# A change to a kernel

A Trainium2 kernel in raw Bass. Each change is traced through the code before it is run; then its result is given, and at the end why.

## The inputs

The reference program's inputs, by name, type and shape:

~~~text
L0_attn_u: float32 [4, 1024, 256]
L0_attn_log_neg_real: float32 [64]
L0_attn_imag: float32 [64]
L0_attn_B_mat: float32 [64, 256]
L0_attn_C_mat: float32 [256, 64]
L0_attn_D: float32 [256]
L0_attn_gamma: float32 [256]
L0_attn_beta: float32 [256]
L0_ffn_gate_w: float32 [64, 256]
L0_ffn_gate_bias: float32 [64]
L0_ffn_eg_w: float32 [64, 128, 256]
L0_ffn_eu_w: float32 [64, 128, 256]
L0_ffn_ed_w: float32 [64, 256, 128]
L0_ffn_sg_w: float32 [256, 256]
L0_ffn_su_w: float32 [256, 256]
L0_ffn_sd_w: float32 [256, 256]
L1_attn_Wq: float32 [256, 1024]
L1_attn_bq: float32 [1024]
L1_attn_Wk: float32 [256, 1024]
L1_attn_bk: float32 [1024]
L1_attn_Wv: float32 [256, 1024]
L1_attn_bv: float32 [1024]
L1_attn_Wo: float32 [1024, 256]
L1_attn_bo: float32 [256]
L1_ffn_w_gate: int32 [768, 256]
L1_ffn_w_up: int32 [768, 256]
L1_ffn_w_down: int32 [256, 768]
~~~

## The kernel

This version passes the check below. Parts that the changes do not touch are left out, as marked.

~~~python
import math
from contextlib import ExitStack
import concourse.bass as bass
from concourse import mybir
ALU = mybir.AluOpType
ACT = mybir.ActivationFunctionType
AX = mybir.AxisListType
F32 = mybir.dt.float32
BF16 = mybir.dt.bfloat16
I32 = mybir.dt.int32
P = 128
BATCH, SEQ, D = 4, 1024, 256
T = BATCH * SEQ
NT = T // P
DC = D // P
NS = 64
E, GROUPS, TOPG, TOPK = 64, 8, 4, 6
# ... lines 18 to 23 left out
STREAM = 32
FILLS, ZERO_ROW = 16, 4 * ROW
H, C = 16, 64
# ... lines 27 to 35 left out
def view(ap, dims, offset=0):
    return bass.AP(tensor=ap.tensor, offset=ap.offset + offset, ap=[list(ap.ap[0])] + [list(d) for d in dims])
def wait(eng, sem, value):
    if isinstance(value, int) and value <= 0:
        return
    eng.wait_ge(sem, value)
def settle(eng, sem):
    eng.sem_inc(sem, 1)
class Chain:
    def __init__(self, eng, sem):
        self.eng, self.sem, self.n = eng, sem, 0
# ... lines 47 to 57 left out
    def sb(self, name, shape, dt=F32):
        return self.ctx.enter_context(self.nc.sbuf_tensor(f"{self.tag}_{name}", shape, dt))
    def ps(self, name, shape=(P, 512), dt=F32):
        return self.ctx.enter_context(self.nc.psum_tensor(f"{self.tag}_{name}", list(shape), dt))
    def sem(self, name):
        return self.ctx.enter_context(self.nc.semaphore(f"{self.tag}_{name}"))
def tokens(ap):
    return ap.rearrange("(n p) d -> p n d", p=P)
def make_constants(nc, a, k):
    k.ident = a.sb("ident", [P, P])
    k.before = a.sb("before", [P, P])
# ... lines 69 to 106 left out
def normalise_and_route(nc, k, io, scratch):
    with ExitStack() as ctx:
# ... lines 109 to 114 left out
        sel, key, top8 = a.sb("sel", [P, E, NT]), k.key, k.top8
# ... lines 116 to 127 left out
        turned, evacuated, logit_done, score_done, zeroed = (
            a.sem(s) for s in ("turned", "evac", "logit", "score", "zeroed"))
# ... lines 130 to 138 left out
        with nc.Block(no_gpsimd_drain=True) as block:
# ... lines 140 to 198 left out
            def _(pe):
# ... lines 200 to 207 left out
                for n in range(NT + 2):
                    if n < NT:
                        pe.wait_ge(xn_done, n + 1)
                        wait(pe, evacuated, n - 3)
                        for c in range(DC):
                            ins = nc.tensor.transpose(turn[n % 4][:, c, :], k.xn[:, n, c * P:(c + 1) * P], k.ident[:])
# ... lines 214 to 329 left out
def fetch_weights(k, io, sp, i, j):
    at = i + j * STREAM
    rows = io["experts"].rearrange("(e p) d -> p e d", p=P)
    fetch = sp.value_load(k.fetch[0:1, at:at + 1], min_val=0, max_val=2 * E - 1)
    sp.dma_start(k.w[j][:].unsqueeze(1), rows[:, bass.ds(fetch // 2, 1), :], cond=fetch % 2).then_inc(k.w_in[j], 16)
def recurrence_and_shared(nc, k, io, scratch):
    with ExitStack() as ctx:
# ... lines 337 to 360 left out
        HALF = SEQ // 512
        pair = lambda x, p: x[:, 2 * p:2 * p + 2, :].rearrange("p n d -> p (n d)")
        with nc.Block(no_gpsimd_drain=True) as block:
# ... lines 364 to 496 left out
            def _(pe):
                pe.wait_ge(w_in, W_ALL)
                def states_in(b):
                    for h in range(HALF):
                        n = b * HALF + h
                        wait(pe, z_free, n - 1)
                        for c in range(DC):
                            ins = nc.tensor.matmul(z[h][:], bT[:, c, :], k.xnT[:, 4 * n:4 * n + 4, c, :],
                                                   start=(c == 0), stop=(c == DC - 1))
                        ins.then_inc(z_done, 1)
                def outputs(b):
                    pe.wait_ge(hs_done, b + 1)
                    pe.wait_ge(diag_done, DC)
                    for p in range(4 * b, 4 * b + 4):
                        wait(pe, u_done, p - 1)
                        for i in range(2):
# ... lines 513 to 515 left out
                            for h in range(DC):
                                ins = nc.tensor.matmul(y[p % 2][:, i * D + h * P:i * D + (h + 1) * P], k.xnT[:, n, h, :],
                                                       diag[:, h, :], start=False, stop=(h == DC - 1),
                                                       skip_group_check=True)
                        ins.then_inc(y_done, 1)
                def up(q):
                    for i in range(NSH):
                        n = q * NSH + i
                        wait(pe, sh_done, n)
                        for dst, w in ((ups, suT), (gps, sgT)):
                            for c in range(DC):
                                ins = nc.tensor.matmul(dst[:], w[:, c, i * P:(i + 1) * P],
# ... lines 528 to 530 left out
                def down(q):
                    pe.wait_ge(sh_done, NSH * (q + 1))
                    for p in range(2 * q, 2 * q + 2):
                        wait(pe, sy_free, p - 1)
                        for u in range(2):
# ... lines 536 to 539 left out
                            ins = nc.tensor.matmul(out, k.ones[0:1, :], beta[0:1, :], start=False, stop=True,
                                                   skip_group_check=True)
# ... lines 542 to 556 left out
def routed_experts(nc, k, io, scratch):
    RING, HALF_RING = SLOT_BLOCKS // STREAM, SLOT_BLOCKS // STREAM // 2
    TURNS = STREAM
    with ExitStack() as ctx:
# ... lines 561 to 563 left out
        xT = [a.sb(f"xT{j}", [P, DC, P]) for j in range(RING)]
# ... lines 565 to 569 left out
        row = [a.sb(f"row{u}", [P, RING], I32) for u in range(2)]
# ... lines 571 to 575 left out
        turned, xT_ready, gu_done, gate_ready, hid_ready, y_done, y_ready = (
            a.sem(s) for s in ("turned", "xT", "gu", "gate", "hid", "y_done", "y_ready"))
# ... lines 578 to 582 left out
        x_in, y_out = ([a.sem(f"{s}{j}") for j in range(RING)] for s in ("x_in", "y_out"))
# ... lines 584 to 589 left out
        with nc.Block(no_gpsimd_drain=True) as block:
# ... lines 591 to 611 left out
            def _(pe):
                def turn(j, i):
                    pe.wait_ge(x_in[j], i * 16 + 16)
                    wait(pe, xT_ready, done(i, j) - 2)
                    for c in range(DC):
                        ins = nc.tensor.transpose(tr[j % 2][:, c, :], xr[:, j, c * P:(c + 1) * P], k.ident[:])
                    ins.then_inc(turned, 1)
                def up(j, i):
# ... lines 620 to 622 left out
                    for s in range(2):
                        for c in range(DC):
                            ins = nc.tensor.matmul(gu[j % 2][:, s, :], w[j][:, (2 * s + c) * P:(2 * s + c + 1) * P],
# ... lines 626 to 669 left out
            def _(dve):
# ... lines 671 to 727 left out
                def turn(i, u):
                    for j in range(RING):
                        dve.wait_ge(turned, done(i, j))
                        wait(dve, gu_done, done(i, j) - RING)
                        nc.vector.tensor_copy(xT[j][:], tr[j % 2][:]).then_inc(xT_ready, 1)
# ... lines 733 to 758 left out
            def _(sp):
                x_rows = scratch["slot_x"].rearrange("(b p) d -> p b d", p=P)
                def load_x(i, j):
                    wait(sp, turned, done(i, j) - RING)
# ... lines 763 to 792 left out
def combine(nc, k, io, scratch):
    with ExitStack() as ctx:
        a = Alloc(nc, ctx, "cmb")
        RING, TURN_RING, GROUP, LATE, DIAG = 5, 4, 4, 2, 5
# ... lines 797 to 801 left out
        xT = a.sb("xT", [P, TURN_RING, DC, P])
# ... lines 803 to 806 left out
        first_done, diag_ready, acc_done, summed, moments, pow_done, xn_done, turned, evacuated = (
            a.sem(s) for s in ("first", "diag", "acc", "summed", "moments", "pow", "xn", "turned", "evac"))
        x2_done, x2_out, bo_in, w_in, dequant = (a.sem(s) for s in ("x2", "x2_out", "bo_in", "w_in", "dequant"))
# ... lines 810 to 813 left out
        with nc.Block(no_gpsimd_drain=True) as block:
            @block.gpsimd
            def _(pool):
                c = Chain(pool, pool_step)
                for g in range(NT // GROUP):
                    pool.wait_ge(moments, (g + 1) * GROUP)
# ... lines 820 to 823 left out
            def _(dve):
# ... lines 825 to 861 left out
                def normalise(g):
                    dve.wait_ge(pow_done, g + 1)
                    for n in range(g * GROUP, (g + 1) * GROUP):
                        v.tensor_scalar(k.xn[:, n, 0:D], k.x[:, n, :], mv[:, n, 0:1], rstd[:, n:n + 1],
                                        ALU.subtract, ALU.mult).then_inc(xn_done, 1)
                    dve.wait_ge(xn_done, (g + 1) * GROUP)
                    dve.wait_ge(bo_in, 16)
                    v.tensor_tensor(k.x[:, members(g), :], k.x[:, members(g), :],
                                    view(bo[:], [[0, GROUP], [1, D]]), ALU.add).then_inc(x2_done, 1)
# ... lines 871 to 890 left out
            def _(pe):
                for n in range(NT + AFTER):
                    if n < NT:
# ... lines 894 to 896 left out
                        for j in range(DIAG):
                            ins = nc.tensor.matmul(acc[n % 2][:, 0:D], diag[n % 4][:, j, :], y[n % RING][:, j, :],
                                                   start=(j == 0), stop=(j == DIAG - 1))
                        ins.then_inc(acc_done, 1)
                    if n >= AFTER:
# ... lines 902 to 904 left out
                        for c in range(DC):
                            ins = nc.tensor.transpose(tr[i % 2][:, c, :], k.xn[:, i, c * P:(c + 1) * P], k.ident[:])
                        ins.then_inc(turned, 1)
            @block.scalar
            def _(act):
                def weigh(n):
                    wait(act, acc_done, n - 3)
                    for j in range(DIAG):
                        ins = nc.scalar.activation(diag[n % 4][:, j, :], k.ident[:], ACT.Copy,
                                                   scale=k.choice_w[:, j, n:n + 1])
                    ins.then_inc(diag_ready, 1)
                weigh(0)
                weigh(1)
                for n in range(NT + AFTER):
                    if n + 2 < NT:
                        weigh(n + 2)
                    if n >= AFTER:
                        i = n - AFTER
                        act.wait_ge(turned, i + 1)
                        wait(act, xT_out[i % TURN_RING], 16 * (i // TURN_RING))
                        nc.scalar.copy(xT[:, i % TURN_RING], tr[i % 2][:]).then_inc(evacuated, 1)
# ... lines 926 to 929 left out
            def _(sp):
# ... lines 931 to 934 left out
                def store(g):
                    sp.wait_ge(x2_done, g + 1)
                    sp.dma_start(tokens(scratch["x2"])[:, members(g), :], k.x[:, members(g), :]).then_inc(x2_out, 16)
                for n in range(RING):
                    load(n)
                sp.dma_start(bo[:], io["bo"].partition_broadcast(P)).then_inc(bo_in, 16)
# ... lines 941 to 943 left out
                def load_stage(i):
                    name, c = (("wgT", DC), ("wuT", DC), ("wdT", HT))[i]
                    sp.dma_start(stage[i][:].rearrange("p (c n) -> p c n", c=c),
                                 io[name].rearrange("(c p) n -> p c n", p=P)).then_inc(stage_in, 16)
                BIAS, STAGE, WO = {5: 0, 6: 1, 7: 2}, {9: 0, 11: 1, 13: 2}, 16
                for n in range(RING, NT):
# ... lines 950 to 954 left out
                    if n == WO:
                        sp.dma_start(k.wo[:], io["Wo"].rearrange("(c p) n -> p c n", p=P)).then_inc(w_in, 16)
                    if n % GROUP == 0 and n >= 3 * GROUP:
                        store(n // GROUP - 3)
                for g in range(NT // GROUP - 3, NT // GROUP):
                    store(g)
                sp.wait_ge(evacuated, NT)
                sp.dma_start(scratch["xT"][NT], xT[:, TURN_RING - 1].rearrange("p c t -> p (c t)")
                             ).then_inc(xT_out[TURN_RING - 1], 16)
                sp.wait_ge(x2_out, 16 * NT // GROUP)
# ... lines 965 to 967 left out
                    sp.wait_ge(xT_out[j], 16 * (NT // TURN_RING + (j == TURN_RING - 1)))
RANGE = C // 2
# ... lines 970 to 987 stand in the diff
EXP_AND_LN = "natural_log_exp_and_others"
def attention_and_ffn(nc, k, io, scratch):
    with ExitStack() as ctx:
        a = Alloc(nc, ctx, "at")
        wqkv, bias, part_rows, wo, wgT, wuT, wdT = k.wqkv, k.bias, k.part_rows, k.wo, k.wgT, k.wuT, k.wdT
# ... lines 993 to 1002 stand in the diff
        log_den, inv = (a.sb(s, [P, NB * P]) for s in ("log_den", "inv"))
        inv2 = log_den
# ... lines 1005 to 1016 stand in the diff
        kp_ready, vp_ready, mult_done, sub_done, exp_done, pv_done = (
            a.sem(s) for s in ("kp", "vp", "mult", "sub", "exp", "pv"))
        num_done, den_done, log_done, inv_ready, newton = (
            a.sem(s) for s in ("num_done", "den_done", "log_done", "inv_ready", "newton"))
        silu_done, hid_done, acc_done, y_ready, settled, zeroed = (
            a.sem(s) for s in ("silu", "hid", "acc", "y_ready", "settled", "zeroed"))
# ... lines 1023 to 1027 left out
                    tile(i * BODY + (FIRST + j), j % 2)
        def first(t):
            return isinstance(t, int) and t == 0
# ... lines 1031 to 1060 stand in the diff
            return nc.vector.tensor_tensor(out, other, keys, ALU.mult)
        with nc.Block() as block:
            @block.sync
            def _(sp):
                def load(t, u):
                    if not isinstance(t, int) or t >= 2:
                        sp.wait_ge(work_done, work_use(t - 2, "U2"))
                        settle(sp, settled)
# ... lines 1069 to 1081 stand in the diff
                    if not first(t):
                        finish(t - 1)
                load(0, 0)
                tile_loop(sp, tile)
                finish(NT - 1)
                sp.wait_ge(y_out, 16 * NT)
            @block.gpsimd
# ... lines 1089 to 1096 stand in the diff
                        nc.gpsimd.tensor_tensor(rows(m[h], FRONT), turned(k_top), rows(m[h], FRONT), ALU.mult).then_inc(max_step, 1)
                    elif step == 1:
# ... lines 1099 to 1111 stand in the diff
                            pool.wait_ge(max_step, t * 6 + (3 + 3 * unit_of(c)))
                        pool.wait_ge(mult_done, count(t, c))
                        nc.gpsimd.tensor_tensor(part(s_slot, c), part(s_slot, c), by_query(m[unit_of(c)][:], c),
                                                ALU.subtract).then_inc(sub_done, 1)
                        if c in MAXIMA_HERE:
                            maxima(t, 1, MAXIMA_HERE[c])
                        if c in MAXIMA_NEXT:
# ... lines 1119 to 1124 stand in the diff
                for t in pv_slot + s_slot:
# ... lines 1126 to 1131 stand in the diff
            def _(act):
# ... lines 1133 to 1152 stand in the diff
                    nc.scalar.copy(vv[:], source[:]).then_inc(v_out, 1)
                def keep_up(t, r, use):
                    act.wait_ge(work_done, use)
                    wait(act, hid_done, t)
# ... lines 1157 to 1167 stand in the diff
                    act.wait_ge(den_done, count(t, NCH - 1 if h else NTRI - 1))
                    wait(act, newton, n * 3)
                    nc.scalar.activation(log_den[:], den[h][:], ACT.Ln).then_inc(log_done, 1)
                    act.wait_ge(log_done, n + 1)
                    nc.scalar.activation(inv[:], log_den[:], ACT.Exp, scale=-1.0).then_inc(inv_ready, 1)
                def silu(t):
                    act.wait_ge(up_out, t * NUP + NUP)
# ... lines 1175 to 1184 stand in the diff
                        act.wait_ge(sub_done, count(t, c))
                        nc.scalar.activation(part(s_slot, c), part(s_slot, c), ACT.Exp, scale=C ** -0.5
                                             ).then_inc(exp_done, 1)
# ... lines 1188 to 1194 stand in the diff
                            reciprocal(t, 0)
                        if c == KEEP_V1:
                            keep_v(t * 2 + 1, work_use(t, "V1"))
                        if c in KEEP_UP:
                            r = KEEP_UP[c]
                            keep_up(t, r, work_use(t, f"U{r}"))
                        if c == SILU:
                            silu(t)
                        if c in KEEP_K:
# ... lines 1204 to 1209 stand in the diff
                            show_k(t, u, 1)
                        if c == SHOW_K_NEXT:
                            show_k(t + 1, 1 - u, 0)
                nc.scalar.preload_act_table_set(EXP_AND_LN)
                keep_k(0, 0, 0)
# ... lines 1215 to 1220 stand in the diff
            @block.vector
            def _(dve):
                v = nc.vector
# ... lines 1224 to 1240 stand in the diff
                    if step == 0:
                        dve.wait_ge(work_done, use)
                        wait(dve, max_step, t * 6)
                        v.tensor_tensor_scan(k_top[:, cols], flat(keep_max), source[:], 0.0, ALU.add, ALU.max
                                             ).then_inc(scanned, 1)
                    else:
                        v.tensor_tensor_scan(k_low[:, cols], flat(keep_min), source[:], 0.0, ALU.add, ALU.min
                                             ).then_inc(scanned, 1)
                def divide(t, h, step):
                    n = t * 2 + h
                    if step == 0:
                        dve.wait_ge(inv_ready, n + 1)
                        v.tensor_tensor(den[h][:], den[h][:], inv[:], ALU.mult).then_inc(newton, 1)
                    elif step == 1:
                        dve.wait_ge(newton, n * 3 + 1)
                        v.scalar_tensor_tensor(out=inv2[:], in0=den[h][:], scalar=2.0, in1=inv[:],
                                               op0=ALU.subtract, op1=ALU.mult).then_inc(newton, 1)
                    else:
                        dve.wait_ge(newton, n * 3 + 2)
                        dve.wait_ge(num_done, count(t, NCH - 1 if h else NTRI - 1))
                        wait(dve, acc_done, t)
                        v.scalar_tensor_tensor(out=attnT[:, NB * h:NB * h + NB, :].rearrange("p c t -> p (c t)"),
                                               in0=num[h][:], scalar=-1.0, in1=inv2[:], op0=ALU.mult, op1=ALU.mult
                                               ).then_inc(newton, 1)
# ... lines 1265 to 1274 stand in the diff
                    for c in range(NCH):
                        if not AHEAD < c <= BACK:
                            products(t, c)
                        if AHEAD <= c < BACK:
                            products(t, c + 1)
                        if c >= LAG:
# ... lines 1281 to 1286 stand in the diff
                        if c in DIVIDE_PAST and not first(t):
                            divide(t - 1, 1, DIVIDE_PAST[c])
                        if c in DIVIDE_HERE:
                            divide(t, 0, DIVIDE_HERE[c])
                        if c == OUTPUT and not first(t):
                            output(t - 1)
                for half in range(2):
                    for step in range(2):
                        scan(0, half, step, half + 1, source=(work, first_k)[half])
                dve.wait_ge(padded, 4)
                tile_loop(dve, tile)
                for c in range(NCH - LAG, NCH):
                    times_v(NT - 1, c)
                for step in range(3):
                    divide(NT - 1, 1, step)
# ... lines 1302 to 1313 stand in the diff
                        for h in range(2):
                            tile = 2 * r + h
                            for c in range(DC):
                                ins = nc.tensor.matmul(work[:, (2 * s + h) * P:(2 * s + h + 1) * P],
                                                       w[:, c, tile * P:(tile + 1) * P], xT[u][:, c, :],
# ... lines 1319 to 1334 stand in the diff
                        wait(pe, newton, t * 6 + (3 * h - 4))
                    pe.wait_ge(exp_done, count(t, c))
                    sum_rows(den[h], s_slot, c).then_inc(den_done, 1)
                def sum_num(t, c):
                    h = unit_of(c)
                    if c in (0, NTRI):
                        wait(pe, newton, t * 6 + (3 * h - 3))
                    pe.wait_ge(pv_done, count(t, c))
                    sum_rows(num[h], pv_slot, c).then_inc(num_done, 1)
                def down(t, step):
                    if step == 0:
                        pe.wait_ge(hid_done, t + 1)
                        wait(pe, y_ready, t)
                    if step < 3:
                        for i in (2 * step, 2 * step + 1):
                            nc.tensor.matmul(misc[:, 0:D], hid[:, i // 2, i % 2, :], wdT[:, i, :], start=(i == 0),
# ... lines 1351 to 1354 left out
                    for i in (2 * step - 6, 2 * step - 5):
                        ins = nc.tensor.matmul(misc[:, 0:D], attnT[:, i, :], wo[:, i, :], start=False,
# ... lines 1357 to 1363 stand in the diff
                        up(u, 0)
                    elif c == 4:
                        pe.wait_ge(up_out, t * NUP + 1)
                        project(t + 1, 1 - u, 1, 0)
                    elif c == 8:
                        pe.wait_ge(k_out, t * 2 + 3)
                        project(t + 1, 1 - u, 1, 1)
# ... lines 1371 to 1391 stand in the diff
                        prepare(t, u, c)
                        if c:
# ... lines 1394 to 1399 stand in the diff
                            down(t, DOWN_HERE[c])
                project(0, 0, 1, 0)
                project(0, 0, 1, 1, into=first_k)
# ... lines 1403 to 1416 stand in the diff
def lay_out_shared(k, a):
    first = {"xnT": (NT, D), "bT": (DC, P), "cT": (D,), "sgT": (DC, NSH * P), "suT": (DC, NSH * P), "sdT": (NSH, D),
             "beta": (D,), "zeros": (ZERO_ROW,), "bu": (2, SEQ), "gamma": (D,)}
    last = {"wq": (DC, HC), "wk": (DC, HC), "wv": (DC, HC), "wo": (HC // P, D), "wgT": (DC, HID), "wuT": (DC, HID),
            "wdT": (HT, D), "keep_max": (H // 2, C), "keep_min": (H // 2, C)}
    sizes = lambda table: sum(math.prod(shape) for shape in table.values())
    region = a.sb("region", [P, max(sizes(first), sizes(last))])
    def carve(table):
        parts, at = [], 0
        for shape in table.values():
            part = region[:, at:at + math.prod(shape)]
# ... lines 1428 to 1433 left out
    k.wqkv = [wq, wk, wv]
    k.bias, k.part_rows = a.sb("bias", [P, 3, HC], BF16), a.sb("part_rows", [P, P], BF16)
# ... lines 1436 to 1444 left out
            k.slot = b.sb("slot", [P, NT, 8], I32)
# ... lines 1446 to 1461 left out
def kernel(**inputs):
# ... lines 1463 to 1488 left out
    io = {n: nc.dram_tensor(n, v.shape, mybir.dt.from_np(v.dtype), kind="ExternalInput").ap()
          for n, v in arrays.items()}
    io["out"] = nc.dram_tensor("out", (T, D), F32, kind="ExternalOutput").ap()
# ... lines 1492 to 1497 left out
~~~

## The check

Each version is built for the chip and then run in the instruction-level simulator with its race detector on. The run must end, and the outputs must be finite and agree with the reference within bounds. A version can fail by a data race, a semaphore race, a deadlock, NaN or inf, wrong values, a read of memory that it has not written, or a refusal by the build. The simulator fills memory that was never written with NaN and refuses most reads of bytes that still belong to an earlier tile. The race detector takes semaphore waits and drains, with what follows from them, as order. Queue order serves between TensorE's matmuls and transposes, except in the row-tile case below; on another engine it does not order a compute instruction's write after an earlier compute instruction's read, whatever the distance. It also counts as data races, when nothing orders them, two engines on one PSUM bank and 32-partition quadrant, reads included; two matmuls from different row tiles of one tiling mode into one bank and quadrant; and two Pool instructions in which different Q7 cores both read or both write the same 16 partitions, the cores being counted from each operand's start partition. A wait on an engine's compute instruction covers its earlier compute instructions. Most reads of SBUF or PSUM bytes last written under another tensor's name are refused, padding included.

## Change 1, to the kernel above

~~~diff
--- before.py
+++ after.py
@@ -970,18 +970,27 @@
 HALF = RANGE * H
 BLK = 8
 NB = RANGE // BLK
-ROWS = 4
-FRONT = (ROWS - 1) * H
-QL = FRONT + HALF
-FULL, TAIL = ROWS * HALF, 64
+TOP = BLK
+SHORT = RANGE - TOP
+REST = SHORT * H
+AW = TOP * H
+TRI = (((0, 3), (27, 5), (3, 3), (22, 5), (6, 3), (17, 5), (9, 4), (13, 4)),
+       ((0, 4), (18, 6), (4, 4), (13, 5), (8, 5)))
+NTRI = len(TRI[0])
+NRECT = 8
+RECT_ROWS = RANGE // NRECT
+NCH = NTRI + NRECT + len(TRI[1])
+FAR = NTRI + NRECT
+FRONT = (6 - 1) * H
+QW = (HALF, REST)
+FULL, TAIL = 3 * HALF, 64
 LEAST = 65
 HU = H // 2
-NTRI = 2 * NB
-TRI_ORDER = ((0, 7, 2, 5, 4, 3, 6, 1), (0, 1, 2, 3, 4, 7, 6, 5))
-NCH = 3 * NTRI
+GROUP = 2
+NGROUP = TOP // GROUP
 S_RING, PV_RING = 6, 4
 NUP = HT // 2
-USES = {"U0": 1, "K0": 2, "K1": 3, "V1": 4, "U1": 5, "U2": 6, "Q0": 7, "V0": 8, "Q1": 9}
+USES = {"U0": 1, "K0": 2, "K1": 3, "V1": 4, "U1": 5, "U2": 6, "Q0": 7, "QA": 8, "V0": 9, "Q1": 10}
 NWORK = len(USES)
 LAG = 3
 FIRST, BODY = 2, 10
@@ -993,10 +1002,12 @@
         keep_max, keep_min = k.keep_max, k.keep_min
         s_slot = [a.sb(f"s{i}", [P, FULL + TAIL]) for i in range(S_RING)]
         pv_slot = [a.sb(f"pv{i}", [P, FULL + TAIL]) for i in range(PV_RING)]
-        q = [a.sb(f"q{i}", [P, QL]) for i in range(2)]
-        m = [a.sb(f"m{i}", [P, QL]) for i in range(2)]
-        k_near, vv, fall = (a.sb(s, [P, HALF]) for s in ("k_near", "v", "fall"))
-        k_far = [a.sb(f"k_far{u}", [P, HALF]) for u in range(2)]
+        q = [a.sb(f"q{i}", [P, FRONT + QW[i]]) for i in range(2)]
+        m = [a.sb(f"m{i}", [P, FRONT + QW[i]]) for i in range(2)]
+        vv, fall = (a.sb(s, [P, HALF]) for s in ("v", "fall"))
+        k_all = [a.sb(f"k_all{u}", [P, C * H]) for u in range(2)]
+        top_p = a.sb("top_p", [P, C * AW])
+        top_q, top_m, top_fall, top_den = (a.sb(s, [P, AW]) for s in ("top_q", "top_m", "top_fall", "top_den"))
         k_low, k_top = (a.sb(s, [P, H * C]) for s in ("k_low", "k_top"))
         xT = [a.sb(f"xT{i}", [P, DC, P]) for i in range(2)]
         x2 = a.sb("x2", [P, D])
@@ -1005,12 +1016,13 @@
         attnT = a.sb("attnT", [P, HC // P, P])
         gu_sb = a.sb("gu_sb", [P, NUP, 2, 2, P])
         hid = a.sb("hid", [P, NUP, 2, P])
-        out_sb = a.sb("out_sb", [P, D])
         num, den = [a.ps(f"num{i}") for i in range(2)], [a.ps(f"den{i}") for i in range(2)]
         kp, vp = a.ps("kp"), a.ps("vp")
         work, misc = a.ps("work"), a.ps("misc")
         first_k, first_q, first_v = num[0], num[1], den[1]
         x2_in, y_out, padded = (a.sem(s) for s in ("x2_in", "y_out", "padded"))
+        top_kept, top_step, rows_done, top_pv, top_summed = (
+            a.sem(s) for s in ("top_kept", "top_step", "rows_done", "top_pv", "top_summed"))
         xT_in = [a.sem(f"xT_in{u}") for u in range(2)]
         work_done, k_out, q_out, v_out, up_out, scanned, max_step = (
             a.sem(s) for s in ("work_done", "k_out", "q_out", "v_out", "up_out", "scanned", "max_step"))
@@ -1031,30 +1043,32 @@
         def count(t, c):
             return t * NCH + (c + 1)
         def work_use(t, name):
-            return t * NWORK + (5 + USES[name])
+            return t * NWORK + (6 + USES[name])
         def is_rect(c):
-            return NTRI <= c < 2 * NTRI
+            return NTRI <= c < FAR
         def unit_of(c):
             return 0 if c < NTRI else 1
-        def triangle(c):
-            start = TRI_ORDER[unit_of(c)][c % NTRI] * ROWS
-            return start, (RANGE - start) * H
+        def lines(c):
+            return RECT_ROWS if is_rect(c) else TRI[unit_of(c)][c - (FAR if unit_of(c) else 0)][1]
+        def offset(c):
+            return 0 if is_rect(c) else TRI[unit_of(c)][c - (FAR if unit_of(c) else 0)][0]
+        def width(c):
+            return (QW[unit_of(c)] // H - offset(c)) * H
+        def first_query(c):
+            return TOP if unit_of(c) else 0
         def slot(ring, c):
             return ring[c % len(ring)]
         def part(ring, c):
-            n = HALF if is_rect(c) else triangle(c)[1]
-            return view(slot(ring, c)[:], [[n, ROWS], [1, n]], FULL - ROWS * n)
+            n, rows = width(c), lines(c)
+            return view(slot(ring, c)[:], [[n, rows], [1, n]], FULL - rows * n)
         def by_row(ap):
-            return bass.AP(tensor=ap.tensor, offset=ap.offset, ap=[ap.ap[0], ap.ap[1], [H, RANGE], [1, H]])
+            return bass.AP(tensor=ap.tensor, offset=ap.offset, ap=[ap.ap[0], ap.ap[1], [H, SHORT], [1, H]])
         def by_query(x, c):
-            if is_rect(c):
-                return view(x, [[0, ROWS], [1, HALF]], FRONT)
-            return view(x, [[-H, ROWS], [1, triangle(c)[1]]], FRONT)
+            return view(x, [[0 if is_rect(c) else -H, lines(c)], [1, width(c)]], FRONT)
         def by_key(x, c):
             if is_rect(c):
-                return view(x, [[H, ROWS], [0, RANGE], [1, H]], (c - NTRI) * ROWS * H)
-            start, n = triangle(c)
-            return view(x, [[0, ROWS], [1, n]], start * H)
+                return view(x, [[H, RECT_ROWS], [0, SHORT], [1, H]], (c - NTRI) * RECT_ROWS * H)
+            return view(x, [[0, lines(c)], [1, width(c)]], (first_query(c) + offset(c)) * H)
         def multiply(out, other, keys, c):
             if is_rect(c):
                 return nc.vector.tensor_tensor(by_row(out), by_row(other), keys, ALU.mult)
@@ -1069,13 +1083,12 @@
                     sp.dma_start(xT[u][:].rearrange("p c t -> p (c t)"),
                                  scratch["xT"][bass.ds(t, 1)].rearrange("o p n -> (o p) n")).then_inc(xT_in[u], 16)
                 def finish(t):
-                    wait(sp, y_ready, t)
-                    settle(sp, settled)
+                    wait(sp, y_out, 16 * t)
                     sp.dma_start(x2[:], tokens(scratch["x2"])[:, bass.ds(t, 1), :].rearrange("p o d -> p (o d)")
                                  ).then_inc(x2_in, 16)
                     sp.wait_ge(y_ready, t + 1)
                     settle(sp, settled)
-                    sp.dma_start(tokens(io["out"])[:, bass.ds(t, 1), :].rearrange("p o d -> p (o d)"), out_sb[:]
+                    sp.dma_start(tokens(io["out"])[:, bass.ds(t, 1), :].rearrange("p o d -> p (o d)"), x2[:]
                                  ).then_inc(y_out, 16)
                 def tile(t, u):
                     load(t + 1, 1 - u)
@@ -1089,8 +1102,9 @@
             def _(pool):
                 def maxima(t, h, step):
                     n = t * 2 + h
-                    turned = lambda x: view(x[:], [[-1, RANGE], [C, H]], h * RANGE + RANGE - 1)
-                    rows = lambda x, at=0: view(x[:], [[H, RANGE], [1, H]], at)
+                    count_q = QW[h] // H
+                    turned = lambda x: view(x[:], [[-1, count_q], [C, H]], h * RANGE + count_q - 1)
+                    rows = lambda x, at=0: view(x[:], [[H, count_q], [1, H]], at)
                     if step == 0:
                         pool.wait_ge(scanned, t * 4 + 4)
                         pool.wait_ge(q_out, n + 1)
@@ -1099,13 +1113,22 @@
                         nc.gpsimd.tensor_tensor(rows(fall), turned(k_low), rows(fall), ALU.mult).then_inc(max_step, 1)
                     else:
                         pool.wait_ge(max_step, n * 3 + 2)
-                        nc.gpsimd.tensor_tensor(m[h][:, FRONT:QL], m[h][:, FRONT:QL], fall[:], ALU.subtract
-                                                ).then_inc(max_step, 1)
+                        nc.gpsimd.tensor_tensor(m[h][:, FRONT:FRONT + QW[h]], m[h][:, FRONT:FRONT + QW[h]],
+                                                fall[:, 0:QW[h]], ALU.subtract).then_inc(max_step, 1)
+                def top_maxima(t):
+                    turned = lambda x: view(x[:], [[-1, TOP], [C, H]], C - 1)
+                    rows = lambda x: view(x[:], [[H, TOP], [1, H]])
+                    pool.wait_ge(scanned, t * 4 + 4)
+                    pool.wait_ge(top_kept, t + 1)
+                    nc.gpsimd.tensor_tensor(rows(top_m), turned(k_top), rows(top_m), ALU.mult).then_inc(top_step, 1)
+                    nc.gpsimd.tensor_tensor(rows(top_fall), turned(k_low), rows(top_fall), ALU.mult).then_inc(top_step, 1)
+                    pool.wait_ge(top_step, t * 3 + 2)
+                    nc.gpsimd.tensor_tensor(top_m[:], top_fall[:], top_m[:], ALU.subtract).then_inc(top_step, 1)
                 def gated(t):
                     pool.wait_ge(silu_done, t + 1)
                     nc.gpsimd.tensor_tensor(hid[:], hid[:], gu_sb[:, :, 1], ALU.mult).then_inc(hid_done, 1)
-                MAXIMA_HERE, MAXIMA_NEXT = {3: 0, 4: 1, 5: 2}, {21: 0, 22: 1, 23: 2}
-                GATED = 20
+                MAXIMA_HERE, MAXIMA_NEXT = {3: 0, 4: 1, 5: 2}, {18: 0, 19: 1, 20: 2}
+                GATED, TOP_MAXIMA = 18, 20
                 def tile(t, u):
                     for c in range(NCH):
                         if c in (0, NTRI):
@@ -1119,6 +1142,9 @@
                             maxima(t + 1, 0, MAXIMA_NEXT[c])
                         if c == GATED:
                             gated(t)
+                        if c == TOP_MAXIMA:
+                            top_maxima(t + 1)
+                nc.gpsimd.memset(top_p[:], 0.0).then_inc(zeroed, 1)
                 for h in range(2):
                     nc.gpsimd.memset(q[h][:, 0:FRONT], 0.0).then_inc(padded, 1)
                     nc.gpsimd.memset(m[h][:, 0:FRONT], 1.0e30).then_inc(padded, 1)
@@ -1126,6 +1152,7 @@
                     nc.gpsimd.memset(t[:, FULL:FULL + TAIL], 0.0).then_inc(zeroed, 1)
                 for step in range(3):
                     maxima(0, 0, step)
+                top_maxima(0)
                 pool.wait_ge(padded, 4)
                 tile_loop(pool, tile)
             @block.scalar
@@ -1133,20 +1160,40 @@
                 def keep_k(t, u, half, source=work):
                     act.wait_ge(scanned, t * 4 + (half * 2 + 2))
                     wait(act, kp_ready, t * 2 - 1)
-                    for low, dst in ((0, k_near), (RANGE, k_far[u])):
-                        ins = nc.scalar.copy(view(dst[:], [[H, RANGE], [1, HU]], half * HU),
+                    for low, at in ((0, HALF), (RANGE, 0)):
+                        ins = nc.scalar.copy(view(k_all[u][:], [[H, RANGE], [1, HU]], at + half * HU),
                                              view(source[:], [[-1, RANGE], [C, HU]], low + RANGE - 1))
                     ins.then_inc(k_out, 1)
                 def keep_q(t, h, use, source=work):
                     n = t * 2 + h
                     act.wait_ge(work_done, use)
                     past = (t - 1) * NCH + (NCH if h else NTRI)
+                    wide = QW[h]
                     wait(act, mult_done, past)
-                    nc.scalar.copy(q[h][:, FRONT:QL], source[:])
+                    nc.scalar.copy(q[h][:, FRONT:FRONT + wide], source[:, 0:wide])
                     wait(act, sub_done, past)
-                    nc.scalar.activation(m[h][:, FRONT:QL], source[:], ACT.Relu)
+                    nc.scalar.activation(m[h][:, FRONT:FRONT + wide], source[:, 0:wide], ACT.Relu)
                     wait(act, max_step, n * 3)
-                    nc.scalar.activation(fall[:], source[:], ACT.Relu, scale=-1.0).then_inc(q_out, 1)
+                    nc.scalar.activation(fall[:, 0:wide], source[:, 0:wide], ACT.Relu, scale=-1.0).then_inc(q_out, 1)
+                def keep_top(t, use):
+                    act.wait_ge(work_done, use)
+                    wait(act, top_step, t * 3)
+                    nc.scalar.activation(top_q[:], work[:, 0:AW], ACT.Copy, scale=C ** -0.5)
+                    nc.scalar.activation(top_m[:], work[:, 0:AW], ACT.Relu, scale=C ** -0.5)
+                    nc.scalar.activation(top_fall[:], work[:, 0:AW], ACT.Relu, scale=-C ** -0.5).then_inc(top_kept, 1)
+                def top_rows(t, u, low, high):
+                    if low == 0:
+                        act.wait_ge(top_step, t * 3 + 3)
+                        act.wait_ge(k_out, t * 2 + 2)
+                        wait(act, top_summed, t)
+                    for n in range(low, high):
+                        row, head = divmod(n, H)
+                        ins = nc.scalar.activation(view(top_p[:], [[AW, C - row]], row * AW + n),
+                                                   view(k_all[u][:], [[H, C - row]], row * H + head), ACT.Exp,
+                                                   bias=top_m[:, n:n + 1], scale=top_q[:, n:n + 1],
+                                                   accum_out=top_den[:, n:n + 1])
+                        if n % (GROUP * H) == GROUP * H - 1:
+                            ins.then_inc(rows_done, 1)
                 def keep_v(n, use, source=work):
                     act.wait_ge(work_done, use)
                     wait(act, vp_ready, n)
@@ -1157,11 +1204,14 @@
                     nc.scalar.copy(gu_sb[:, r].rearrange("p s h t -> p (s h t)"), work[:]).then_inc(up_out, 1)
                 def show_k(t, u, h):
                     act.wait_ge(k_out, t * 2 + 2)
-                    wait(act, mult_done, t * NCH + h * 2 * NTRI)
-                    nc.scalar.copy(kp[:], (k_far[u] if h else k_near)[:]).then_inc(kp_ready, 1)
+                    wait(act, mult_done, t * NCH + h * FAR)
+                    at = 0 if h else HALF
+                    nc.scalar.copy(kp[:], k_all[u][:, at:at + HALF]).then_inc(kp_ready, 1)
                 def show_v(t, h):
                     act.wait_ge(v_out, t * 2 + (h + 1))
-                    wait(act, pv_done, t * NCH + h * 2 * NTRI)
+                    wait(act, pv_done, t * NCH + h * FAR)
+                    if h:
+                        act.wait_ge(top_pv, t * 2 * NGROUP + NGROUP)
                     nc.scalar.copy(vp[:], vv[:]).then_inc(vp_ready, 1)
                 def reciprocal(t, h):
                     n = t * 2 + h
@@ -1175,10 +1225,11 @@
                     wait(act, acc_done, t)
                     nc.scalar.activation(hid[:], gu_sb[:, :, 0], ACT.Silu).then_inc(silu_done, 1)
                     nc.scalar.preload_act_table_set(EXP_AND_LN)
-                SHOW_V, SHOW_K_FAR, SHOW_K_NEXT = {1: 0, 17: 1}, 13, 21
-                KEEP_Q1, KEEP_V1, KEEP_Q0, KEEP_V0 = 0, 13, 19, 22
+                SHOW_V, SHOW_K_FAR, SHOW_K_NEXT = {1: 0, 17: 1}, 13, 18
+                KEEP_Q1, KEEP_V1, KEEP_Q0, KEEP_TOP, KEEP_V0 = 0, 13, 16, 17, 18
                 SUMS_PAST, SUMS_HERE = 2, 14
-                KEEP_UP, SILU = {4: 0, 15: 1, 17: 2}, 18
+                KEEP_UP, SILU = {4: 0, 14: 1, 15: 2}, 16
+                ROWS_AT = [8] * 16
                 KEEP_K = {8: 0, 12: 1}
                 def tile(t, u):
                     for c in range(NCH):
@@ -1188,7 +1239,7 @@
                         if c in SHOW_V:
                             show_v(t, SHOW_V[c])
                         if c == KEEP_Q1:
-                            keep_q(t, 1, t * NWORK + 5)
+                            keep_q(t, 1, t * NWORK + 6)
                         if c == SUMS_PAST and not first(t):
                             reciprocal(t - 1, 1)
                         if c == SUMS_HERE:
@@ -1204,6 +1255,10 @@
                             keep_k(t + 1, 1 - u, KEEP_K[c])
                         if c == KEEP_Q0:
                             keep_q(t + 1, 0, work_use(t, "Q0"))
+                        if c == KEEP_TOP:
+                            keep_top(t + 1, work_use(t, "QA"))
+                        if c < len(ROWS_AT):
+                            top_rows(t, u, sum(ROWS_AT[:c]), sum(ROWS_AT[:c + 1]))
                         if c == KEEP_V0:
                             keep_v(t * 2 + 2, work_use(t, "V0"))
                         if c == SHOW_K_FAR:
@@ -1215,6 +1270,8 @@
                 keep_k(0, 0, 1, source=first_k)
                 keep_q(0, 0, 3, source=first_q)
                 keep_v(0, 4, source=first_v)
+                keep_top(0, 5)
+                act.wait_ge(zeroed, 1)
                 show_k(0, 0, 0)
                 tile_loop(act, tile)
                 reciprocal(NT - 1, 1)
@@ -1224,17 +1281,23 @@
                 def products(t, c):
                     if c in (0, NTRI):
                         dve.wait_ge(q_out, t * 2 + (1 + unit_of(c)))
-                    if c in (0, 2 * NTRI):
-                        dve.wait_ge(kp_ready, t * 2 + (1 + c // (2 * NTRI)))
+                    if c in (0, FAR):
+                        dve.wait_ge(kp_ready, t * 2 + (1 + c // FAR))
                     wait(dve, den_done, count(t, c - S_RING))
                     wait(dve, pv_done, count(t, c - S_RING))
                     multiply(part(s_slot, c), by_query(q[unit_of(c)][:], c), by_key(kp[:], c), c).then_inc(mult_done, 1)
                 def times_v(t, c):
                     dve.wait_ge(exp_done, count(t, c))
-                    if c in (0, 2 * NTRI):
-                        dve.wait_ge(vp_ready, t * 2 + (1 + c // (2 * NTRI)))
+                    if c in (0, FAR):
+                        dve.wait_ge(vp_ready, t * 2 + (1 + c // FAR))
                     wait(dve, num_done, count(t, c - PV_RING))
                     multiply(part(pv_slot, c), part(s_slot, c), by_key(vp[:], c), c).then_inc(pv_done, 1)
+                def top_times_v(t, far, g):
+                    dve.wait_ge(rows_done, t * NGROUP + (g + 1))
+                    at = (0 if far else RANGE) * AW + g * GROUP * H
+                    piece = view(top_p[:], [[AW, RANGE], [H, GROUP], [1, H]], at)
+                    v.tensor_tensor(piece, piece, view(vp[:], [[H, RANGE], [0, GROUP], [1, H]]), ALU.mult
+                                    ).then_inc(top_pv, 1)
                 def scan(t, half, step, use, source=work):
                     flat = lambda x: x[:].rearrange("p h c -> p (h c)")
                     cols = slice(half * HALF, (half + 1) * HALF)
@@ -1265,10 +1328,11 @@
                 def output(t):
                     dve.wait_ge(acc_done, t + 1)
                     dve.wait_ge(x2_in, 16 * (t + 1))
-                    wait(dve, y_out, 16 * t)
-                    v.tensor_tensor(out_sb[:], misc[:, 0:D], x2[:], ALU.add).then_inc(y_ready, 1)
+                    v.tensor_tensor(x2[:], misc[:, 0:D], x2[:], ALU.add).then_inc(y_ready, 1)
                 SCAN = {8: (0, 0), 9: (0, 1), 12: (1, 0), 13: (1, 1)}
-                DIVIDE_PAST, DIVIDE_HERE = {5: 0, 6: 1, 7: 2}, {20: 0, 21: 1, 22: 2}
+                DIVIDE_PAST, DIVIDE_HERE = {5: 0, 6: 1, 7: 2}, {17: 0, 18: 1, 19: 2}
+                TOP_V = {7: ((0, 0),), 11: ((0, 1),), 15: ((0, 2),), 18: ((0, 3),),
+                         19: ((1, 0), (1, 1)), 20: ((1, 2), (1, 3))}
                 OUTPUT = 14
                 AHEAD, BACK = 3, 8
                 def tile(t, u):
@@ -1281,6 +1345,8 @@
                             times_v(t, c - LAG)
                         elif not first(t):
                             times_v(t - 1, NCH + c - LAG)
+                        for far, g in TOP_V.get(c, ()):
+                            top_times_v(t, far, g)
                         if c in SCAN:
                             half, step = SCAN[c]
                             scan(t + 1, half, step, work_use(t, f"K{half}"))
@@ -1302,12 +1368,12 @@
                 output(NT - 1)
             @block.tensor
             def _(pe):
-                def project(t, u, which, half, into=work):
+                def project(t, u, which, half, into=work, low=0, high=HALF):
                     pe.wait_ge(xT_in[u], 8 * (t - u) + 16)
-                    cols = slice(half * HALF, half * HALF + HALF)
+                    cols, out = slice(half * HALF + low, half * HALF + high), into[:, 0:high - low]
                     for c in range(DC):
-                        nc.tensor.matmul(into[:], xT[u][:, c, :], wqkv[which][:, c, cols], start=(c == 0), stop=False)
-                    nc.tensor.matmul(into[:], part_rows[:], bias[:, which, cols], start=False, stop=True
+                        nc.tensor.matmul(out, xT[u][:, c, :], wqkv[which][:, c, cols], start=(c == 0), stop=False)
+                    nc.tensor.matmul(out, part_rows[:], bias[:, which, cols], start=False, stop=True
                                      ).then_inc(work_done, 1)
                 def up(u, r):
                     for s, w in ((0, wgT), (1, wuT)):
@@ -1319,16 +1385,29 @@
                                                        start=(c == 0), stop=(c == DC - 1))
                     ins.then_inc(work_done, 1)
                 def sum_rows(dst, ring, c):
-                    buf, n = slot(ring, c), HALF if is_rect(c) else triangle(c)[1]
-                    for x in range(ROWS):
+                    buf, n, rows = slot(ring, c), width(c), lines(c)
+                    block = first_query(c) // BLK
+                    for x in range(rows):
                         late = 0 if is_rect(c) else x * H
                         for b in range(math.ceil((n - late) / P)):
-                            at = FULL - (ROWS - x) * n + late + b * P
+                            at = FULL - (rows - x) * n + late + b * P
                             wide = max(LEAST, min(P, n - late - b * P))
-                            ins = nc.tensor.matmul(dst[0:wide, b * P:(b + 1) * P], buf[:, at:at + wide], k.ident[:],
+                            ins = nc.tensor.matmul(dst[0:wide, (block + b) * P:(block + b + 1) * P],
+                                                   buf[:, at:at + wide], k.ident[:],
                                                    start=(c in (0, NTRI) and x == 0 and b == 0), stop=False,
                                                    is_transpose=True, skip_group_check=True)
                     return ins
+                def sum_top_den(t):
+                    pe.wait_ge(rows_done, t * NGROUP + NGROUP)
+                    nc.tensor.matmul(den[1][:, 0:P], top_den[:], k.ident[:], start=False, stop=False,
+                                     is_transpose=True, skip_group_check=True)
+                def sum_top_num(t, far):
+                    pe.wait_ge(top_pv, t * 2 * NGROUP + (NGROUP + NGROUP * far))
+                    for key in range(0 if far else RANGE, RANGE if far else C):
+                        ins = nc.tensor.matmul(num[1][:, 0:P], top_p[:, key * AW:(key + 1) * AW], k.ident[:],
+                                               start=False, stop=False, is_transpose=True, skip_group_check=True)
+                    if far:
+                        ins.then_inc(top_summed, 1)
                 def sum_den(t, c):
                     h = unit_of(c)
                     if c in (0, NTRI):
@@ -1357,7 +1436,8 @@
                                                stop=(i == HC // P - 1))
                     if step == 6:
                         ins.then_inc(acc_done, 1)
-                DOWN_HERE, DOWN_PAST = {20: 0, 21: 1, 22: 2, 23: 3}, {2: 4, 5: 5, 8: 6}
+                DOWN_HERE, DOWN_PAST = {18: 0, 19: 1, 20: 2}, {1: 3, 2: 4, 5: 5, 8: 6}
+                TOP_NUM, TOP_DEN = {18: 0, 20: 1}, 19
                 def prepare(t, u, c):
                     if c == 2:
                         pe.wait_ge(q_out, t * 2 + 2)
@@ -1371,21 +1451,24 @@
                     elif c == 12:
                         pe.wait_ge(k_out, t * 2 + 4)
                         project(t, u, 2, 1)
-                    elif c == 14:
+                    elif c == 13:
                         pe.wait_ge(v_out, t * 2 + 2)
                         up(u, 1)
-                    elif c == 15:
+                    elif c == 14:
                         pe.wait_ge(up_out, t * NUP + 2)
                         up(u, 2)
-                    elif c == 17:
+                    elif c == 15:
                         pe.wait_ge(up_out, t * NUP + 3)
                         project(t + 1, 1 - u, 0, 0)
-                    elif c == 19:
+                    elif c == 16:
                         pe.wait_ge(q_out, t * 2 + 3)
+                        project(t + 1, 1 - u, 0, 1, low=0, high=AW)
+                    elif c == 17:
+                        pe.wait_ge(top_kept, t + 2)
                         project(t + 1, 1 - u, 2, 0)
-                    elif c == 22:
+                    elif c == 18:
                         pe.wait_ge(v_out, t * 2 + 3)
-                        project(t + 1, 1 - u, 0, 1)
+                        project(t + 1, 1 - u, 0, 1, low=AW)
                 def tile(t, u):
                     for c in range(NCH):
                         sum_den(t, c)
@@ -1394,6 +1477,10 @@
                             sum_num(t, c - 1)
                         elif not first(t):
                             sum_num(t - 1, NCH - 1)
+                        if c in TOP_NUM:
+                            sum_top_num(t, TOP_NUM[c])
+                        if c == TOP_DEN:
+                            sum_top_den(t)
                         if c in DOWN_PAST and not first(t):
                             down(t - 1, DOWN_PAST[c])
                         if c in DOWN_HERE:
@@ -1403,14 +1490,16 @@
                 project(0, 0, 0, 0, into=first_q)
                 project(0, 0, 2, 0, into=first_v)
                 pe.wait_ge(k_out, 1)
-                project(0, 0, 0, 1)
+                project(0, 0, 0, 1, low=0, high=AW)
+                pe.wait_ge(top_kept, 1)
+                project(0, 0, 0, 1, low=AW)
                 pe.wait_ge(k_out, 2)
                 pe.wait_ge(q_out, 1)
                 pe.wait_ge(v_out, 1)
-                pe.wait_ge(zeroed, PV_RING + S_RING)
+                pe.wait_ge(zeroed, PV_RING + S_RING + 1)
                 tile_loop(pe, tile)
                 sum_num(NT - 1, NCH - 1)
-                for step in range(4, 7):
+                for step in range(3, 7):
                     down(NT - 1, step)
 class Shared:
     pass
~~~

### Trace

1. The hunks in order.
   - Constants: `ROWS`, `QL` and `TRI_ORDER` go. `TRI`, `NCH`, `FAR`, `QW`, `FULL = 3 * HALF` and `TOP` arrive. `S_RING, PV_RING = 6, 4` stays as context. `USES` gains "QA".
   - Buffers: `k_near`/`k_far` become `k_all`; `top_p`, `top_q`, `top_m`, `top_fall`, `top_den` are added; `out_sb` goes; five semaphores are added.
   - Helpers: `work_use` adds 6; `lines`, `offset`, `width`, `part`, `by_row`, `by_query`, `by_key` are rewritten. `slot` is untouched.
   - sync: `finish` reuses `x2` and waits on `y_out`.
   - Pool: `maxima` takes per-unit widths; `top_maxima` and a memset of `top_p` are added.
   - scalar: `keep_k`, `keep_q`, `show_k`, `show_v` change; `keep_top` and `top_rows` are new; positions move.
   - vector: `FAR` in the waits, `top_times_v`, `output` into `x2`, new positions.
   - tensor: `project` gets low/high; `sum_rows`, `sum_top_den`, `sum_top_num`, `prepare` and the start-up change.

2. Constants by number. RANGE = 32, H = 16, HALF = 512, TOP = 8, SHORT = 24, REST = 384, AW = 128. `TRI[0]` has 8 entries whose (offset, rows) pairs cover 0..31 once. `TRI[1]` has 5 and covers 0..23. NTRI = 8, NRECT = 8, FAR = 16, NCH = 8 + 8 + 5 = 21. It was 24.

3. Does every chunk fit FULL = 1536? Unit 0: (0,3) gives 512·3 = 1536; (9,4) gives 368·4 = 1472; (17,5) gives 240·5 = 1200. Rectangles: 384·4 = 1536. Unit 1: 384·4 = 1536, 320·4 = 1280, 256·5 = 1280, 176·5 = 880, 96·6 = 576. All fit, so `FULL - rows * n` is never negative. FRONT = 5·16 covers the largest step back, six rows. These bounds close.

4. `work` ordering. Start-up makes six increments: K0, K1, Q0, V0, QA, Q1. `keep_top(0, 5)` and `keep_q(t, 1, t * NWORK + 6)` match. In a tile the uses run U0 7, K0 8, K1 9, V1 10, U1 11, U2 12, Q0 13, QA 14, V0 15, Q1 16, and 16 = 1·10 + 6. Each new projection waits for the preceding evacuation: `q_out` t·2+3 before QA, `top_kept` t+2 before V0, `v_out` t·2+3 before Q1. The bank is never shared between PE and ACT.

5. `x2` reuse. `output(t)` waits `x2_in` 16(t+1), writes `x2` and raises `y_ready`; the store waits `y_ready`, and the next load waits `y_out` 16·t. The single buffer is ordered.

6. `top_p`. The Pool memset raises `zeroed`, and ACT waits 1 before any `top_rows`. `accum_out` writes all 128 columns of `top_den` by n = 127. Before tile t, `top_rows` waits `top_summed` ≥ t, raised after the last `sum_top_num`. `sum_top_den` comes at c = 19, before the c = 20 transposes whose completion raises `top_summed`, and the Trainium skill states that matmuls complete in program order. Reads and refills of both buffers are ordered.

7. The rings, with NCH = 21. The line is `return ring[c % len(ring)]`, and c runs inside the tile. With the former 24, 24 % 6 = 0 and 24 % 4 = 0, so tile boundaries preserved the rotation. Now 21 % 6 = 3 and 21 % 4 = 1. Does the slot wait still name the last user?
   `products(t, c)` waits `den_done` and `pv_done` for `count(t, c - S_RING)`. For t = 1, c = 0 that is 21 − 6 + 1 = 16, the count of chunk 15 of tile 0. Chunk 15 used slot 15 % 6 = 3. The slot to be written is 0, and its last user in tile 0 is chunk 18 (18 % 6 = 0), whose count is 19. The wait is three chunks short.

8. Does another wait cover chunk 18? At tile 1, c = 0, DVE runs `products(1, 0)` first, which writes `part(s_slot, 0)`: slot 0, columns 0 to 1535. Then it reaches `times_v(t - 1, NCH + c - LAG)`, which is chunk 18 of tile 0 and reads slot 0, columns 1536 − 5·176 = 656 to 1535 (entry (13,5)). Program order therefore overwrites exponentials before they are multiplied by v, on every schedule.
   The PE reader is `sum_den(0, 18)`: it waits `exp_done` 19 and transposes from the same columns. Other waits before `products(1, 0)`:
   - `q_out` 3 comes from ACT c = 16, fed by the Q0 projection at PE c = 15.
   - `kp_ready` 3 comes from `show_k` at ACT c = 18. It depends on ACT work and on `work` projections up to V0, issued at PE c = 17, before `sum_den(18)`.
   - `products(0, 20)` needs `den_done` 15; `times_v(0, 17)` needs `num_done` 14.
   - `divide(0, 0, ...)` reaches only `num_done` 8; `top_times_v` waits on `rows_done` from ACT.

   None reaches `den_done` 19. The DVE write and the PE read of slot 0 have no order between them.

9. Next trips: `products(1, 1)` waits 17 while slot 1 was last used by chunk 19 (20 needed); `products(1, 2)` waits 18 while slot 2 belongs to chunk 20 (21 needed). In the other ring, `times_v(1, 0)` writes `pv_slot[0]` after `num_done` 21 − 4 + 1 = 18, but slot 0 was last used by chunk 20 (20 % 4 = 0), which needs 21. Both rings break at every tile boundary.

10. Space. The printed attention buffers come to about 148 KB per partition, `wqkv`, `wo`, MLP weights and masks in `region` to about 55 KB, and `bias` 6 KB, near the limit of about 208 KiB. The `first` table and the other constants are partly left out, so a total cannot be formed; a refusal stays possible but unshown.

11. Forecast. The `work` bank, `x2` and `top_p` close. The ring rotation does not: from tile 1 DVE writes a score slot that PE still reads for chunk 18 of tile 0, with a wait three chunks short. Wrong values would follow at the end as well, but the race detector should meet the unordered accesses first. A data race is expected.

Verdict before the run: it fails with a data race (chance of passing: 4 in 100).

### Result

The version failed with a data race.

~~~text
RaceCondition: Single-core race (core 0)
WRITE(at_s0) without proper synchronization with prior op READ(at_s0) which is PE instruction #2869, but this WRITE is only synchronized with PE instructions through #2856.
Prior Instruction I-21897 :  PE Matmult wait:S[at_exp]>=19 out=[dt.float32@at_den1_set+128:[[512, 128], [1, 128]]] in=[dt.float32@k_ident_set:[[128, 128], [1, 128]], dt.float32@at_s0_set+256:[[1600, 128], [1, 128]]] start_tensor_calc=False stop_tensor_calc=False is_transpose=True tile_size=(128, 128) tile_position=(0, 0) 
Current Instruction I-18483 : DVE TensorTensor wait:S[at_pv]>=16 out=[dt.float32@at_s0_set:[[1600, 128], [1, 1536]]] in=[dt.float32@at_q0_set+80:[[592, 128], [-16, 3], [1, 512]], dt.float32@at_kp_set:[[512, 128], [0, 3], [1, 512]]] op=AluOpType.mult  update:S[at_mult]++1
~~~

## Trying a fix

Step 7 found this: the DVE write to `at_s0` behind `at_pv` >= 16 meets the PE transpose of chunk 18 (`at_exp` >= 19). Step 9 adds `pv_slot`. Both ring lengths must divide `NCH` = 21; 7 and 3 do, still ten slots, which keeps index and waits agreeing.

~~~diff
--- before.py
+++ after.py
@@ -989,5 +989,5 @@
 GROUP = 2
 NGROUP = TOP // GROUP
-S_RING, PV_RING = 6, 4
+S_RING, PV_RING = 7, 3
 NUP = HT // 2
 USES = {"U0": 1, "K0": 2, "K1": 3, "V1": 4, "U1": 5, "U2": 6, "Q0": 7, "QA": 8, "V0": 9, "Q1": 10}
~~~

Across a tile boundary `c - S_RING` and `c - PV_RING` now name each slot's last user. Ten slots keep the space and the `zeroed` count. `times_v` waits one chunk later on PE; the printed waits show no cycle. A hidden risk is `LEAST`: chunk (22, 5) has n = 160, so its 65-wide tail transpose reads 17 live cells of row 1, which may put values out of bounds. A pass is still likelier. Chance of passing: 77 in 100.

The patched version gave wrong values.

~~~text
output 0 (4, 1024, 256): relative error 2.131e-02 (under 2e-2 is asked for); farthest at (3, 365, 196): 992.7903442382812 for 1282.106201171875
~~~

### A second try, on top of the first

The run shows the ring race gone; a second fault that it hid now shows: wrong values, 2.131e-02 against 2e-2. The likely source is `sum_rows`. A row's last block holds rem = n - late - b * P columns, but `LEAST = 65` reads at least 65, running into row x + 1, of which only the first 16(x + 1) columns are padding that `exp` turns to zero. With R = n % 128, rem is R - 16x, so safety needs R >= `LEAST` - 16 = 49. The change's `TRI` entries (6, 3) and (22, 5) give R = 32, both (13, ...) entries 48. Their live cells are added to other queries in `den` and `num`. The former multiples of four gave R = 64 or 0. A repair can bound the over-read: 48 suits R >= 32. Different offsets would not keep eight unit-0 chunks within `FULL`.

~~~diff
--- before.py
+++ after.py
@@ -985,5 +985,5 @@
 QW = (HALF, REST)
 FULL, TAIL = 3 * HALF, 64
-LEAST = 65
+LEAST = 48
 HU = H // 2
 GROUP = 2
~~~

At 48 the over-read is 48 - R + 16x, at most 16(x + 1) for every printed R, and a chunk's last row still ends in the zero `TAIL`. All 128 rows stay in use, so queue order should still serve. The risk is another source of the error in left-out lines. A pass is likelier than not. Chance of passing: 69 in 100.

The patched version passed the check.

The pass confirms that the smaller over-read brings the values within bounds; the error left is not printed, and the patched version was not run on a chip. The patch cures both faults. It gives up one `pv_slot`. "So safety needs R >= `LEAST` - 16 = 49" is false for R = 0, which counts as 128. "rem is R - 16x" holds only where 16x is below R; beyond that the last block holds 128 columns more, so those rows are safe. In `TRI[1]` alone, the offsets 0, 4, 8, 12 and 18 with 4, 4, 4, 6 and 6 rows would also be safe (not run).

## Why change 1 failed

A slot index that restarts each tile agrees with a count that runs on only if `NCH` is a multiple of the ring size. The rule comes from `return ring[c % len(ring)]`; the former 24 protected these lines.

The second run adds a rule: a transpose widened to `LEAST` may run past its row only into cells that hold zero. `sum_rows` sets it, and the former starts in steps of `ROWS = 4` kept it.

A chip would be harmed by the first fault: DVE issues `products(1, 0)` before `times_v(0, 18)`, so slot 0 is overwritten before that multiplication reads it, whatever PE does (not run).

The trace in hindsight. Step 7 decided the first fault. Step 8 is false in its columns: "columns 1536 − 5·176 = 656 to 1535 (entry (13,5))". Chunk 18 is `TRI[1][2]` = (4,4), of width 320, so the columns are 1536 − 4·320 = 256 to 1535, and the message prints the start, `at_s0_set+256`; the conclusion is unaffected. Step 9's further pairs recount correctly; the message names only the slot 0 pair.

Step 3 checks that every chunk fits `FULL`, but not what the 65-wide reads of `sum_rows` take beyond a row, so the second fault went unseen. Step 10's doubt is settled: the failing version built and ran. Step 10 calls the `first` table partly left out; its entries are printed, and only sizes such as `NSH` and `ROW` stand in left-out lines.

To carry over. When a change alters the number of chunks per tile, check that it still divides by every ring whose slot is taken from the chunk index within the tile while its wait counts across tiles; trace the first chunk of the second tile. When it alters the chunk widths, check also what a read with a minimum width takes beyond each row.
